# A change to a kernel

A Trainium2 kernel in raw Bass for eight cores. Each change is traced through the code before it is run; then its result is given, and at the end why.

## The inputs

From the reference program:

~~~python
kernel_name = 'mk_adaln_d1_jaxref_1024_9fa5e2'
~~~

The reference program's inputs, by name, type and shape, before any split over the cores:

~~~text
L0_attn_x: float32 [8, 4096, 1024]
L0_attn_ln_gamma: float32 [1024]
L0_attn_ln_beta: float32 [1024]
L0_attn_W_in: float32 [1024, 4096]
L0_attn_b_in: float32 [4096]
L0_attn_conv_w: float32 [4, 2048]
L0_attn_conv_b: float32 [2048]
L0_attn_W_x: float32 [2048, 96]
L0_attn_W_dt: float32 [64, 2048]
L0_attn_b_dt: float32 [2048]
L0_attn_A_log: float32 [2048, 16]
L0_attn_D: float32 [2048]
L0_attn_W_out: float32 [2048, 1024]
L0_attn_b_out: float32 [1024]
L0_ffn_w1: float32 [4096, 1024]
L0_ffn_b1: float32 [4096]
L0_ffn_w2: float32 [1024, 4096]
L0_ffn_b2: float32 [1024]
L0_c: float32 [8, 1024]
L0_wmod: float32 [1024, 6144]
~~~

## The kernel

This version passes the check below. Parts that the changes do not touch are left out, as marked.

~~~python
import contextlib
import numpy as np
import concourse.bass as bass
import concourse.mybir as mybir
from concourse.bass_utils import run_bass_kernel_spmd
from concourse.alu_op_type import AluOpType as OP
F32 = mybir.dt.float32
BF16 = mybir.dt.bfloat16
AF = mybir.ActivationFunctionType
MAGIC = float(3 * 2 ** 22)
L = 4096
DM = 1024
DI = 2048
NS = 16
DTR = 64
HID = 4096
# ... lines 17 to 48 stand in the diff
LOADS = {"in": G, "out": FT + 16 + 16, "rs": 16}
F0, W0, LN0 = {}, {}, {}
EMPTIED = ""
_w = _l = 0
for _p in ORDER:
    F0[_p], W0[_p], LN0[_p] = len(EMPTIED), _w, _l
    if _p[0] == "mod":
        EMPTIED += "A" * (16 if _p[1] == 0 else 32)
# ... lines 57 to 63 stand in the diff
EMPTIED_N = [emptied(_f) for _f in range(len(EMPTIED))]
# ... lines 65 to 71 stand in the diff
        return nc.dram_tensor(name, shape, F32, kind="ExternalInput").ap()
    def scratch(name, shape):
        return nc.dram_tensor(name, shape, BF16, kind="Internal").ap()
    xs = din("xs", [NSEC, 128, FT, SEC])
    win = din("win", [128, G * PAIR])
    Wx = din("Wx", [128, G * 128])
    Wdt = din("Wdt", [DTR, DI])
    A_log_t = din("A_log_t", [128, G * NS])
    D_diag = din("D_diag", [128, G * 128])
    W_out = din("W_out", [128, FT * G * 128])
# ... lines 82 to 95 left out
    outT = nc.dram_tensor("outT", [DM, L], F32, kind="ExternalOutput").ap()
    win_bf = scratch("win_bf", [128, G * PAIR])
    wout_bf = scratch("wout_bf", [128, FT * G * 128])
    w1q_bf = scratch("w1q_bf", [128, HT * FT * 128])
# ... lines 100 to 107 stand in the diff
    def sb(name, shape, dtype):
        return st.enter_context(nc.sbuf_tensor(name, shape, dtype))
    def ring(name, n, shape, dtype):
        return [sb(f"{name}{i}", shape, dtype) for i in range(n)]
# ... lines 112 to 116 left out
    c_A = sb("c_A", [128, G * NS], F32)
# ... lines 118 to 142 left out
    p_t = ring("p_t", 6, [128, FT], F32)
# ... lines 144 to 146 left out
    st_h = sb("st_h", [128, G * NS], F32)
    st_halo = ring("st_halo", 2, [128, G * 3], BF16)
# ... lines 149 to 164 left out
    r_sr = [b_s[:, 3072 + i * 512:3584 + i * 512] for i in range(2)]
    r_sp = [b_s[:, i * 1024:(i + 1) * 1024].bitcast(F32) for i in range(3)]
    b_dt = b_s[0:64, 4096:4608]
    b_B = b_s[0:16, 4608:5120]
    b_C = b_s[0:16, 5120:5632]
    r_xt = [b_s[:, i * 1024:(i + 1) * 1024].bitcast(F32) for i in range(3)]
    r_xqf = [b_s[:, 3072 + i * 1024:4096 + i * 1024].bitcast(F32) for i in range(3)]
    r_ot = [b_s[:, 5120 + i * 1024:6144 + i * 1024].bitcast(F32) for i in range(2)]
    r_w = ring("r_w", 3, [128, PAIR], BF16)
    r_g = ring("r_g", 2, [128, 4 * SS], BF16)
# ... lines 175 to 183 stand in the diff
    def sem(name):
# ... lines 185 to 191 stand in the diff
    s_pd = sem("s_pd")
    s_pl = sem("s_pl")
    s_pa = sem("s_pa")
# ... lines 195 to 213 left out
    s_srst = [sem(f"s_srst{i}") for i in range(2)]
    s_sust = sem("s_sust")
    s_xd = sem("s_xd")
    s_bcst = sem("s_bcst")
# ... lines 218 to 220 left out
    s_dlst = [sem(f"s_dlst{i}") for i in range(2)]
    s_dust = [sem(f"s_dust{i}") for i in range(2)]
# ... lines 223 to 231 left out
    s_g = [sem(f"s_g{i}") for i in range(2)]
    s_B = [sem(f"s_B{i}") for i in range(8)]
    s_C = [sem(f"s_C{i}") for i in range(8)]
# ... lines 235 to 237 left out
    s_st = sem("s_st")
# ... lines 239 to 241 left out
    s_yv = sem("s_yv")
    s_yg = sem("s_yg")
    s_ygst = [sem(f"s_ygst{i}") for i in range(2)]
    N_CONST = 10
    N_CAST = 5
    SUMS, PAIRS, XDBL, DTS = 0, 4, 4 + 3 * G, 5 + 3 * G
    OUTS, SUM3, W1S, W2S = 0, FT, FT + 2, FT + 2 + HT
# ... lines 249 to 255 stand in the diff
        elif p[0] == "in":
            eng.wait_ge(s_fill, F0[p] + PAIRS + 3 * j + 3)
        elif p[0] == "rs":
# ... lines 259 to 267 left out
    def wait_loaded(eng, wl):
        eng.wait_ge((s_wm if wl in MOD_LOADS else s_wl)[wl % 3], 16 * LOADED_N[wl])
    def wait_r1_free(eng, p):
        b = BEFORE[p]
        while b is not None and b[0] in ("mod", "rs"):
# ... lines 273 to 275 left out
        if b[0] == "in":
            eng.wait_ge(s_du, 8 * (b[1] + 1))
            eng.wait_ge(s_sust, 64 * (b[1] + 1))
        else:
            eng.wait_ge(s_fill, F0[b] + W2S + FT)
    def in_before(p):
        return sum(1 for q in ORDER[:ORDER.index(p)] if q[0] == "in")
    def out_before(p):
        return sum(1 for q in ORDER[:ORDER.index(p)] if q[0] == "out")
    def sp_program(sp):
        for dst, src in ((c_A, A_log_t), (c_gam, v_gamma), (c_bet, v_beta), (c_biu, v_b_in_u),
                         (c_44b, v_b_dt), (p_bout, v_b_out), (c_b1h, v_b1), (p_b2, v_b2), (p_vc, v_c),
                         (p_rows, v_rows)):
            sp.dma_start(out=dst[:], in_=src).then_inc(s_const, 16)
        def load_w(wl, src):
            if wl >= 3:
                wait_used(sp, wl - 3)
# ... lines 293 to 300 stand in the diff
                    sp.dma_start(out=r1f[:, q * 1024:(q + 1) * 1024],
# ... lines 302 to 339 stand in the diff
            if i < 16:
                if i == 0:
                    for k in range(2):
                        sp.wait_ge(s_pst[k], 16 * len(PIECES) // 2)
                load_w(W0[("rs", 0)] + i, w2q_bf[:, i * 2048:(i + 1) * 2048])
        def outp(s, i):
            p = ("out", s)
            if i == 0:
                wait_r1_free(sp, p)
# ... lines 349 to 355 stand in the diff
                                 in_=yg_hbm[s, :, 4 * q:4 * q + 4, :].rearrange("p g t -> p (g t)")
                                 ).then_inc(s_ygl, 16)
                sp.dma_start(out=b_t2[:], in_=t2_hbm[s]).then_inc(s_ygl, 16)
            if i < 16 and i % 2 == 0:
                load_w(W0[p] + i // 2, wout_bf[:, (i // 2) * 2048:(i // 2 + 1) * 2048])
# ... lines 361 to 368 left out
            if i in (22, 24, 26) or (39 <= i < 65 and i % 2 == 1):
# ... lines 370 to 373 left out
                load_w(W0[p] + FT + j, w1q_bf[:, j * 2048:(j + 1) * 2048])
            if i in (65, 67, 69) or (73 <= i < 99 and i % 2 == 1):
                j = (i - 65) // 2 if i < 70 else (i - 67) // 2
                load_w(W0[p] + FT + 16 + j, w2q_bf[:, j * 2048:(j + 1) * 2048])
# ... lines 378 to 382 left out
        def bg(p, i):
            if p[0] == "in":
                inp(p[1], i)
            elif p[0] == "out":
# ... lines 387 to 419 stand in the diff
            load_C(0, q)
# ... lines 421 to 441 stand in the diff
            if u < NU:
                for p, i in BESIDE[u]:
                    bg(p, i)
            k, r = divmod(u, PIECE_UNITS)
            if r == 0 and 1 <= k <= len(PIECES):
                nm, col = PIECES[k - 1]
                sp.wait_ge(s_pc, k)
                sp.dma_start(out=PREP_DST[nm][:, col * 1024:(col + 1) * 1024], in_=pr_b[(k - 1) % 2]
                             ).then_inc(s_pst[(k - 1) % 2], 16)
            if r == 0 and k < len(PIECES):
                nm, col = PIECES[k]
                sp.dma_start(out=pr_f, in_=PREP_SRC[nm][:, col * 1024:(col + 1) * 1024]).then_inc(s_pl, 16)
        for p in EPILOGUE:
            for i in range(phase_steps(p)):
# ... lines 456 to 458 left out
    def act_program(act):
        act.wait_ge(s_const, 16 * (N_CONST))
        act.activation(p_t[0][:], p_vc[:], AF.Tanh, scale=0.5).then_inc(s_aexp, 1)
        act.activation(st_h[:], c_A[:], AF.Exp).then_inc(s_aexp, 1)
        def mean(f, ln):
            act.wait_ge(s_fill, f + 1)
            act.activation(b_m[:], ps_w[f % 2][:], AF.Identity, scale=1.0 / DM)
            act.activation(b_v[:], ps_w[f % 2][:], AF.Square, scale=1.0 / DM).then_inc(s_evA, 1)
# ... lines 467 to 469 left out
        def rstd(ln):
            act.wait_ge(s_ln, 2 * ln + 1)
            act.activation(b_r[:], b_v[:], AF.Exp, scale=-0.5).then_inc(s_ln, 1)
        def mod(part, i):
            p = ("mod", part)
            n = 8 if part == 0 else 16
            if 7 <= i < 7 + n:
                for k in range(2):
# ... lines 478 to 480 left out
                    act.activation(b_modv[:, 16 * part + m:16 * part + m + 1], ps_w[f % 2][:, 0:1], AF.Identity,
                                   scale=0.5).then_inc(s_evA, 1)
        def inp(s, i):
# ... lines 484 to 486 left out
            if 3 <= i < 11:
                q, kind = divmod(i - 3, 2)
                src = r1f[:, q * 1024:(q + 1) * 1024]
                if kind == 0:
                    act.wait_ge(s_x, 64 * (s + 1))
                    act.activation(r2[:, q * 1024:(q + 1) * 1024], src, AF.Identity).then_inc(s_xb, 1)
                else:
                    if q == 0 and in_before(p) >= 1:
                        for k in range(2):
                            act.wait_ge(s_dlst[k], 16 * 4 * in_before(p))
                            act.wait_ge(s_dust[k], 16 * 4 * in_before(p))
# ... lines 498 to 534 left out
            if 35 <= i < 83 and (i - 35) % 3 == 0:
# ... lines 536 to 540 left out
                act.activation(r_uraw[j % 2], ps_w[f % 2][:], AF.Identity, bias=c_biu[:, j:j + 1]).then_inc(s_evA, 1)
            if 36 <= i < 84 and (i - 36) % 3 < 2:
# ... lines 543 to 548 left out
                act.activation(r_th[kind], ps_w[f % 2][:], AF.Tanh, scale=0.5).then_inc(s_th, 1)
            if i == 86:
                f = f0 + XDBL
                act.wait_ge(s_fill, f + 1)
                if in_before(p) >= 1:
                    act.wait_ge(s_bcst, 32 * in_before(p))
# ... lines 555 to 558 left out
                act.activation(b_C, ps_w[f % 2][96:112, :], AF.Identity, scale=0.5).then_inc(s_xd, 1)
                act.activation(b_dt, ps_w[f % 2][0:64, :], AF.Identity, scale=0.5).then_inc(s_evA, 1)
            if 88 <= i < 106:
                k = i - 90
                if 0 <= k < G:
                    act.wait_ge(s_sp, G * s + k + 1)
                    if k >= 4:
                        act.wait_ge(s_dlst[k // 2 % 2], 16 * (4 * s + k // 4))
# ... lines 567 to 570 left out
                if 0 <= k < G:
                    act.wait_ge(s_evA, EMPTIED_N[f0 + DTS + k])
                    act.activation(r_sp[k % 3], r_sp[k % 3], AF.Exp, scale=-1.0, bias=c_44[:]).then_inc(s_sp, 1)
# ... lines 574 to 581 left out
        def rs(i):
            if i >= 6 and i % 2 == 0 and i < 22:
# ... lines 584 to 586 left out
                act.activation(c_rs[:, m:m + 1], ps_w[f % 2][:, 0:1], AF.Identity).then_inc(s_evA, 1)
        def outp(s, i):
# ... lines 589 to 591 left out
            if 5 <= i < 21 and i % 2 == 1:
# ... lines 593 to 595 left out
                act.activation(r_xt[k % 3], r_xt[k % 3], AF.Identity, bias=c_gabo[:, m:m + 1]).then_inc(s_xc, 1)
            if 9 <= i < 22 and (i - 9) % 4 == 0:
                q = (i - 9) // 4
                act.wait_ge(s_evD, EMPTIED_N[f0 + 2 * q + 1])
                if q == 0:
                    for k in range(2):
                        act.wait_ge(s_dlst[k], 16 * 4 * in_before(p))
                        act.wait_ge(s_dust[k], 16 * 4 * in_before(p))
# ... lines 604 to 611 left out
            if 27 <= i < 37:
                k = i - 29
                if k >= 0:
                    act.wait_ge(s_cl, FT * s + k + 1)
                    act.activation(b_t2[:, k * SEC:(k + 1) * SEC], r_xqf[k % 3], AF.Identity, bias=c_nmagic[:]
                                   ).then_inc(s_xq, 1)
                k = i - 27
                if k < FT:
                    act.wait_ge(s_z, 2 * ln + 1 + k // 4)
                    if k == 0:
                        for h in range(2):
                            act.wait_ge(s_srst[h], 16 * 8 * in_before(p))
                        act.wait_ge(s_bcst, 32 * in_before(p))
# ... lines 625 to 628 left out
                    act.activation(r_xqf[k % 3], r2[:, k * SEC:(k + 1) * SEC], AF.Identity,
                                   scale=c_s16cb[:, k:k + 1], bias=c_b16sb[:, k:k + 1]).then_inc(s_af, 1)
            if 38 <= i < 70:
# ... lines 632 to 634 left out
                act.activation(b_u[:, k * SEC:(k + 1) * SEC], ps_w[f % 2][:], AF.Identity, scale=1.0 / 64.0,
                               bias=c_b1h[:, k:k + 1]).then_inc(s_evA, 1)
            if 73 <= i < 105 and i % 4 == 1:
# ... lines 638 to 641 left out
                act.activation(r_ot[m % 2], b_x1[:, m * SEC:(m + 1) * SEC], AF.Identity, bias=c_x1b[:, m:m + 1]
                               ).then_inc(s_x1c, 1)
        def bg(p, i):
# ... lines 645 to 648 left out
            elif p[0] == "rs":
                rs(i)
            else:
                mod(p[1], i)
        def decay(u):
            j, n = divmod(u, NS)
            g = j % G
            if n == 0:
# ... lines 657 to 663 stand in the diff
                bg(p, i)
        decay(0)
        for u in range(NU + 8):
            j, n = divmod(u, NS)
            if u + 1 < NU:
                decay(u + 1)
# ... lines 670 to 681 stand in the diff
            k, r = divmod(u, PIECE_UNITS)
            if k < len(PIECES):
                if r == 2:
                    act.wait_ge(s_pl, 16 * (k + 1))
                    act.activation(pr_f, pr_f, AF.Identity, scale=64.0, bias=c_magic[:]).then_inc(s_pa, 1)
                if r == 4:
# ... lines 688 to 690 left out
                    act.activation(pr_b[k % 2], pr_f, AF.Identity, bias=c_nmagic[:]).then_inc(s_pc, 1)
        for p in EPILOGUE:
            for i in range(phase_steps(p)):
                bg(p, i)
    def dve_program(dve):
# ... lines 696 to 703 left out
        dve.scalar_tensor_tensor(p_t[1][:], p_t[0][:], 1.0, p_vc[:], op0=OP.add, op1=OP.mult).then_inc(s_pd, 1)
        dve.wait_ge(s_pd, 1)
        dve.tensor_copy(p_scbf[:], p_t[1][:]).then_inc(s_pd, 1)
        dve.tensor_scalar(c_A[:], st_h[:], -1.0, None, op0=OP.mult).then_inc(s_cset, 1)
        dve.wait_ge(s_cset, 1)
        dve.memset(st_h[:], 0.0)
        dve.tensor_scalar(c_44b[:], c_44b[:], -1.0, 44.0, op0=OP.mult, op1=OP.add)
        dve.tensor_copy(c_rows[:], p_rows[:]).then_inc(s_pd, 1)
        dve.wait_ge(s_pd, 3)
        dve.tensor_tensor(p_rows[0:64, :], p_rows[0:64, :], c_rows[0:64, :], OP.subtract).then_inc(s_pd, 1)
# ... lines 714 to 716 left out
        dve.tensor_tensor(p_rows[0:32, :], p_rows[0:32, :], c_rows[0:32, :], OP.subtract).then_inc(s_pd, 1)
# ... lines 718 to 720 left out
        dve.tensor_scalar(c_eye4[:], c_eye[:], 4.0, None, op0=OP.mult).then_inc(s_cset, 1)
        def quant_bias(b, first):
            dve.tensor_scalar(b[:], b[:], 64.0, MAGIC, op0=OP.mult, op1=OP.add).then_inc(s_pd, 1)
            dve.wait_ge(s_pd, first + 1)
            dve.tensor_scalar(b[:], b[:], MAGIC - 128.0, MAGIC + 127.0, op0=OP.max, op1=OP.min).then_inc(s_pd, 1)
# ... lines 726 to 731 left out
        def diff(src, half):
            o = half * 4 * SEC
            dve.tensor_tensor(r2[:, o:o + 4 * SEC].rearrange("p (f t) -> p f t", t=SEC),
                              src[:, o:o + 4 * SEC].rearrange("p (f t) -> p f t", t=SEC),
                              b_m[:].unsqueeze(1).broadcast_to((128, 4, SEC)), OP.subtract).then_inc(s_d, 1)
        def norm(ln, half):
            o = half * 4 * SEC
            dve.wait_ge(s_ln, 2 * ln + 2)
            dve.wait_ge(s_d, 2 * ln + 1 + half)
            t = r2[:, o:o + 4 * SEC].rearrange("p (f t) -> p f t", t=SEC)
            dve.tensor_tensor(t, t, b_r[:].unsqueeze(1).broadcast_to((128, 4, SEC)), OP.mult).then_inc(s_z, 1)
        def inp(s, i):
# ... lines 744 to 746 left out
            if s == 0 and i == 2:
                wait_empty(dve, F0[("mod", 0)] + 15)
                dve.tensor_scalar(c_ca1[:], b_modv[:, FT:2 * FT], 1.0, None, op0=OP.add).then_inc(s_pd, 1)
# ... lines 750 to 762 left out
            if 37 <= i < 85 and (i - 37) % 3 < 2:
# ... lines 764 to 767 left out
                if kind == 0:
                    if k >= 2:
                        dve.wait_ge(s_srst[j % 2], 16 * (k // 2))
                    dst = r_sr[j % 2]
                else:
                    dst = r1[:, j * SEC:(j + 1) * SEC]
                dve.scalar_tensor_tensor(dst, r_th[kind], 1.0, ps_w[f % 2][:], op0=OP.add, op1=OP.mult
                                         ).then_inc(s_evD, 1)
            if 92 <= i < 108 and i % 2 == 0:
                k = (i - 92) // 2
                dve.wait_ge(s_dl, G * s + 2 * k + 2)
                if k >= 2:
                    dve.wait_ge(s_dust[k % 2], 16 * (4 * s + k // 2))
                o = (k % 2) * 2 * SEC
                dve.tensor_tensor(r3[:, 4 * SEC + o:4 * SEC + o + 2 * SEC], r3[:, o:o + 2 * SEC],
                                  r1[:, 2 * k * SEC:(2 * k + 2) * SEC], OP.mult).then_inc(s_du, 1)
        PD1 = 10
        def gate(dst, col, first):
            src = b_modv[:, col:col + FT]
            dve.tensor_scalar(p_t[2][:], src, -1.0, None, op0=OP.mult).then_inc(s_pd, 1)
            dve.wait_ge(s_pd, first + 1)
            dve.tensor_tensor(p_t[3][:], p_t[2][:], src, OP.max).then_inc(s_pd, 1)
            dve.wait_ge(s_pd, first + 2)
            dve.tensor_scalar(p_t[4][:], p_t[3][:], 0.25, None, op0=OP.max).then_inc(s_pd, 1)
            dve.tensor_scalar(p_t[5][:], src, 0.0, None, op0=OP.is_ge).then_inc(s_pd, 1)
            dve.wait_ge(s_pd, first + 4)
            dve.tensor_scalar(p_t[3][:], p_t[5][:], 2.0, -1.0, op0=OP.mult, op1=OP.add).then_inc(s_pd, 1)
            dve.wait_ge(s_pd, first + 5)
            dve.tensor_tensor(dst[:], p_t[4][:], p_t[3][:], OP.mult).then_inc(s_pd, 1)
            dve.wait_ge(s_pd, first + 6)
        def mod(part, i):
# ... lines 799 to 801 left out
            if i == 25:
                wait_empty(dve, F0[p] + 31)
                dve.tensor_scalar(c_b1h[:], c_b1h[:], MAGIC, 0.25, op0=OP.subtract, op1=OP.mult).then_inc(s_pd, 1)
# ... lines 805 to 818 left out
        def rs(i):
            if i == 22:
                wait_empty(dve, F0[("rs", 0)] + FT - 1)
# ... lines 822 to 825 left out
                dve.tensor_tensor(c_x1b[:], p_t[1][:], c_gb[:], OP.mult).then_inc(s_pd, 1)
        def outp(s, i):
# ... lines 828 to 830 left out
            if 6 <= i < 22 and i % 2 == 0:
# ... lines 832 to 840 left out
                dve.scalar_tensor_tensor(b_x1[:, m * SEC:(m + 1) * SEC], ps_w[f % 2][:], c_gaq[:, m:m + 1],
                                         r_xt[(FT * s + m) % 3], op0=OP.mult, op1=OP.add).then_inc(s_evD, 1)
# ... lines 843 to 848 left out
            if 28 <= i < 36:
                k = i - 28
                dve.wait_ge(s_af, FT * s + k + 1)
                dve.tensor_scalar(r_xqf[k % 3], r_xqf[k % 3], MAGIC - 128.0, MAGIC + 127.0, op0=OP.max, op1=OP.min
                                  ).then_inc(s_cl, 1)
            if 39 <= i < 71:
# ... lines 855 to 857 left out
                dve.tensor_scalar(t, t, 128.0, 255.0, op0=OP.max, op1=OP.min).then_inc(s_h, 1)
            if 75 <= i < 107 and i % 4 == 3:
# ... lines 860 to 863 left out
                dve.scalar_tensor_tensor(r_ot[m % 2], ps_w[f % 2][:], c_gbs[:, m:m + 1], r_ot[m % 2],
                                         op0=OP.mult, op1=OP.add).then_inc(s_evD, 1)
        def bg(p, i):
# ... lines 867 to 870 left out
            elif p[0] == "rs":
                rs(i)
            else:
                mod(p[1], i)
        def inject(u):
            j, n = divmod(u, NS)
            c, g = divmod(j, G)
# ... lines 878 to 887 stand in the diff
                bg(p, i)
        inject(0)
        for u in range(NU + 8):
            j, n = divmod(u, NS)
            if 1 <= u <= NU:
                for p, i in BESIDE[u - 1]:
                    bg(p, i)
            k, r = divmod(u, PIECE_UNITS)
            if k < len(PIECES) and r == 4:
                dve.wait_ge(s_pa, k + 1)
                dve.tensor_scalar(pr_f, pr_f, MAGIC - 128.0, MAGIC + 127.0, op0=OP.max, op1=OP.min
# ... lines 899 to 906 stand in the diff
                col = u % GU
                dve.wait_ge(s_dA, u + 1)
                dve.wait_ge(s_bt, u + 1)
                if u >= 3:
                    dve.wait_ge(s_tmp, u - 2)
                if 3 <= u < NU - GU + 3:
# ... lines 913 to 919 stand in the diff
                bg(p, i)
    def pe_program(pe):
        def open_bank(f):
# ... lines 923 to 925 left out
        def mod(part, i):
            p = ("mod", part)
            n = 8 if part == 0 else 16
            if 6 <= i < 6 + n:
                if part == 0 and i == 6:
                    pe.wait_ge(s_pd, 2)
                wl = W0[p] + i - 6
                wait_loaded(pe, wl)
                for k in range(2):
                    f = F0[p] + 2 * (i - 6) + k
                    bank = open_bank(f)
                    for t in range(FT):
                        mm = pe.matmul(bank[:, 0:1], r_w[wl % 3][:, (8 * k + t) * 128:(8 * k + t + 1) * 128],
# ... lines 939 to 946 left out
        def inp(s, i):
# ... lines 948 to 950 left out
            if 4 <= i < 12:
                q, kind = divmod(i - 4, 2)
# ... lines 953 to 960 left out
            if 17 <= i < 25:
                q, kind = divmod(i - 17, 2)
# ... lines 963 to 968 left out
                    pe.wait_ge(s_sq, 4 * ln + 4 + q + 1)
                    total(bank, r3, q)
            if 34 <= i < 82:
# ... lines 972 to 985 stand in the diff
                        mm = pe.matmul(bank[:], w[:, k * 128:(k + 1) * 128], r2[:, k * SEC:(k + 1) * SEC],
                                       start=(k == 0), stop=(k == FT - 1))
                elif kind == 1:
                    pe.matmul(bank[:], c_rows[:], c_sel[:, G + j:G + j + 1].broadcast_to((96, SEC)),
# ... lines 990 to 993 left out
                else:
                    wait_empty(pe, f - 2)
                    pe.matmul(bank[:], c_rows[:], c_sel[:, j:j + 1].broadcast_to((96, SEC)), start=True, stop=False)
# ... lines 997 to 1021 left out
        def rs(i):
            if 4 <= i < 20:
                q = i - 4
                m, half = divmod(q, 2)
                f = F0[("rs", 0)] + m
                wl = W0[("rs", 0)] + q
                wait_loaded(pe, wl)
                bank = open_bank(f) if half == 0 else ps_w[f % 2]
                for k in range(16):
                    mm = pe.matmul(bank[:, 0:1], r_w[wl % 3][:, k * 128:(k + 1) * 128], c_ones[:, 0:1],
# ... lines 1032 to 1034 left out
        def outp(s, i):
# ... lines 1036 to 1038 left out
            if 4 <= i < 20:
                m, half = divmod(i - 4, 2)
                f = f0 + m
                wl = W0[p] + m
                if half == 0:
                    if m == 0:
                        pe.wait_ge(s_ygl, 80 * (s + 1))
                    wait_loaded(pe, wl)
# ... lines 1047 to 1065 left out
            if 37 <= i < 69:
                k = i - 37
                f = f0 + W1S + k
                wl = W0[p] + FT + k // 2
                if k == 0:
                    pe.wait_ge(s_xq, FT * (s + 1))
                if k % 2 == 0:
                    wait_loaded(pe, wl)
                bank = open_bank(f)
                for t in range(FT):
                    mm = pe.matmul(bank[:], r_w[wl % 3][:, (k % 2 * 8 + t) * 128:(k % 2 * 8 + t + 1) * 128],
                                   b_t2[:, t * SEC:(t + 1) * SEC], start=(t == 0), stop=(t == FT - 1))
                mm.then_inc(s_fill, 1)
            if 71 <= i < 103:
                m, part = divmod(i - 71, 4)
                f = f0 + W2S + m
                wl = W0[p] + FT + 16 + 2 * m + part // 2
                if part % 2 == 0:
                    wait_loaded(pe, wl)
                if part == 0:
                    open_bank(f)
                for k in range(part * 8, part * 8 + 8):
                    if m == 0:
                        pe.wait_ge(s_h, HT * s + k + 1)
                    mm = pe.matmul(ps_w[f % 2][:], r_w[wl % 3][:, (k % 16) * 128:(k % 16 + 1) * 128],
# ... lines 1091 to 1095 left out
        def bg(p, i):
# ... lines 1097 to 1100 left out
            elif p[0] == "rs":
                rs(i)
            else:
                mod(p[1], i)
        for p in PROLOGUE:
            for i in range(phase_steps(p)):
                bg(p, i)
        for u in range(NU + 8):
            if 2 <= u < NU + 2:
                v = u - 2
                j, n = divmod(v, NS)
# ... lines 1112 to 1127 stand in the diff
                for p, i in BESIDE[u]:
                    bg(p, i)
        for p in EPILOGUE:
            for i in range(phase_steps(p)):
                bg(p, i)
    def pool_program(pool):
        def load_mod(j, wl):
            if wl >= 3:
                wait_used(pool, wl - 3)
            pool.dma_start(out=r_w[wl % 3][:, 0:2048], in_=wmod[:, j * 2048:(j + 1) * 2048]
# ... lines 1138 to 1169 stand in the diff
        block.scalar(act_program)
        block.vector(dve_program)
        block.tensor(pe_program)
        block.gpsimd(pool_program)
# ... lines 1174 to 1181 left out
def make_inputs(args):
    (x, ln_g, ln_b, W_in, b_in, conv_w, conv_b, W_x, W_dt, b_dt, A_log, Dv,
     W_out, b_out, w1, b1, w2, b2, c, wmod_w) = args
# ... lines 1185 to 1198 left out
    win_h = np.ascontiguousarray(np.concatenate([w_u, taps, w_r], axis=2).reshape(128, G * PAIR))
# ... lines 1200 to 1204 left out
    A_h = np.ascontiguousarray(
        A_log.reshape(G, 128, NS).transpose(1, 0, 2).reshape(128, G * NS).astype(f32))
    rows = np.concatenate([conv_b.reshape(G, 128), b_in[DI:].reshape(G, 128)]).astype(f32)
    shared = {
        "win": win_h, "Wx": Wx_h,
        "Wdt": np.ascontiguousarray(W_dt.astype(f32)),
        "A_log_t": A_h, "D_diag": np.ascontiguousarray(diagonals(Dv).reshape(128, G * 128)),
        "W_out": np.ascontiguousarray(tiles(W_out).reshape(128, -1)),
# ... lines 1213 to 1252 left out
~~~

## The check

Each version is built for the chip and then run in the instruction-level simulator with its race detector on. The run must end, and the outputs must be finite and agree with the reference within bounds. A version can fail by a data race, a semaphore race, a deadlock, NaN or inf, wrong values, a read of memory that it has not written, or a refusal by the build. The simulator fills memory that was never written with NaN and refuses most reads of bytes that still belong to an earlier tile.

## Change 1, to the kernel above

~~~diff
--- before.py
+++ after.py
@@ -17,32 +17,36 @@
 SEC = 512
 NSEC = L // SEC
 SS = 1024
-NSS = L // SS
+LENGTH = [512, 1024, 1024, 1024, 512]
+NCH = len(LENGTH)
+FIRST = [sum(LENGTH[:_c]) // SEC for _c in range(NCH)]
+CHUNK = [_c for _c in range(NCH) for _ in range(LENGTH[_c] // SEC)]
+BCOL = [512, 0, 0, 0, 0]
 G = DI // 128
 FT = DM // 128
 HT = HID // 128
 EPS = 1e-5
 PAIR = 2 * FT * 128 + 4 * 128
-NU = NSS * G * NS
+NU = NCH * G * NS
 GU = G * NS
 STEPS = {"mod": 0, "in": 108, "rs": 26, "out": 106}
 def phase_steps(p):
     if p[0] == "mod":
         return {0: 16, 1: 32}[p[1]]
     return STEPS[p[0]]
-PROLOGUE = [("mod", 0), ("in", 0), ("in", 1)]
-CHUNKS = [[("in", 2), ("in", 3), ("mod", 1), ("in", 4)],
-          [("in", 5), ("in", 6), ("rs", 0), ("out", 0)],
-          [("in", 7), ("out", 1), ("out", 2)],
-          [("out", 3), ("out", 4), ("out", 5)]]
-EPILOGUE = [("out", 6), ("out", 7)]
-ORDER = PROLOGUE + [p for c in CHUNKS for p in c] + EPILOGUE
+PROLOGUE = [("mod", 0), ("in", 0)]
+STRETCHES = [(GU, [("in", 1), ("in", 2)]),
+             (3 * GU, [("in", 3), ("in", 4), ("mod", 1), ("in", 5), ("rs", 0), ("out", 0), ("in", 6),
+                       ("out", 1), ("out", 2), ("in", 7), ("out", 3), ("out", 4)]),
+             (GU, [("out", 5), ("out", 6)])]
+EPILOGUE = [("out", 7)]
+ORDER = PROLOGUE + [p for _n, ps in STRETCHES for p in ps] + EPILOGUE
 BEFORE = {ORDER[i]: ORDER[i - 1] if i else None for i in range(len(ORDER))}
 BESIDE = []
-for _c in CHUNKS:
-    _all = [(p, i) for p in _c for i in range(phase_steps(p))]
-    for _u in range(GU):
-        BESIDE.append(_all[len(_all) * _u // GU:len(_all) * (_u + 1) // GU])
+for _n, _ps in STRETCHES:
+    _all = [(p, i) for p in _ps for i in range(phase_steps(p))]
+    for _u in range(_n):
+        BESIDE.append(_all[len(_all) * _u // _n:len(_all) * (_u + 1) // _n])
 FILLS = {"in": "AD" + "AD" + "ADD" * G + "A" + "A" * G,
          "out": "D" * FT + "AD" + "A" * HT + "D" * FT,
          "rs": "A" * FT}
@@ -57,7 +61,7 @@
         _w += 8 if _p[1] == 0 else 16
     else:
         EMPTIED += FILLS[_p[0]]
-        _w += LOADS[_p[0]]
+        _w += LOADS[_p[0]] if _p != ("in", 0) else 0
         _l += {"in": 2, "out": 1, "rs": 0}[_p[0]]
 def emptied(f):
     return EMPTIED[:f + 1].count(EMPTIED[f])
@@ -65,7 +69,7 @@
 MOD_LOADS = {W0[("mod", _k)] + _j for _k in range(2) for _j in range(8 + 8 * _k)}
 LOADED_N = [sum(1 for _v in range(_u % 3, _u + 1, 3) if (_v in MOD_LOADS) == (_u in MOD_LOADS)) for _u in range(_w)]
 PIECES = [("w1", j) for j in range(HT)] + [("w2", j) for j in range(HT)]
-PIECE_UNITS = 5
+PIECE_UNITS = 7
 def build_program():
     nc = bass.Bass("TRN2", target_bir_lowering=False)
     def din(name, shape):
@@ -100,8 +104,8 @@
     w2q_bf = scratch("w2q_bf", [128, FT * HT * 128])
     t2_hbm = scratch("t2_hbm", [NSEC, 128, FT * SEC])
     yg_hbm = scratch("yg_hbm", [NSEC, 128, G, SEC])
-    bc_hbm = scratch("bc_hbm", [NSS * 2, NS, SS])
-    g_hbm = scratch("g_hbm", [NSS, G, 128, 4, SS])
+    bc_hbm = [scratch(f"bc_hbm{c}", [2, NS, LENGTH[c]]) for c in range(NCH)]
+    g_hbm = [scratch(f"g_hbm{c}", [G, 128, 4, LENGTH[c]]) for c in range(NCH)]
     PREP_SRC = {"w1": w1T, "w2": w2T}
     PREP_DST = {"w1": w1q_bf, "w2": w2q_bf}
     st = contextlib.ExitStack()
@@ -175,9 +179,12 @@
     b_B16 = sb("b_B16", [128, NS * SS], BF16)
     b_C16 = sb("b_C16", [128, NS * SS], BF16)
     r_bt = ring("r_bt", 3, [128, SS], BF16)
-    r_h = ring("r_h", 3, [128, SS], F32)
+    b_h = sb("b_h", [128, 3 * SS], F32)
+    r_h = [b_h[:, i * SS:(i + 1) * SS] for i in range(3)]
     r_tmp = ring("r_tmp", 4, [128, SS], BF16)
     r_yg = ring("r_yg", 2, [128, SS], BF16)
+    w_in0 = ([b_B16[:, i * PAIR:(i + 1) * PAIR] for i in range(6)] + [b_C16[:, i * PAIR:(i + 1) * PAIR] for i in range(6)]
+             + [r_g[i][:, 0:PAIR] for i in range(2)] + [b_h[:].bitcast(BF16)[:, i * PAIR:(i + 1) * PAIR] for i in range(2)])
     ps_dA = [st.enter_context(nc.psum_tensor(f"ps_dA{i}", [128, SS], F32)) for i in range(2)]
     ps_y = st.enter_context(nc.psum_tensor("ps_y", [128, SS], F32))
     ps_w = [st.enter_context(nc.psum_tensor(f"ps_w{i}", [128, SEC], F32)) for i in range(2)]
@@ -185,7 +192,8 @@
         return st.enter_context(nc.semaphore(name))
     s_const = sem("s_const")
     s_cast = sem("s_cast")
-    s_win = [sem(f"s_win{i}") for i in range(4)]
+    s_win = [sem(f"s_win{i}") for i in range(G)]
+    s_winst = sem("s_winst")
     s_wo = sem("s_wo")
     s_cset = sem("s_cset")
     s_aexp = sem("s_aexp")
@@ -249,7 +257,7 @@
     def wait_empty(eng, f):
         eng.wait_ge(s_evA if EMPTIED[f] == "A" else s_evD, EMPTIED_N[f])
     def wait_used(eng, wl):
-        p = [q for q in ORDER if W0[q] <= wl][-1]
+        p = [q for q in ORDER if W0[q] <= wl and q != ("in", 0)][-1]
         j = wl - W0[p]
         if p[0] == "mod":
             eng.wait_ge(s_fill, F0[p] + 2 * j + 2)
@@ -293,8 +301,8 @@
             sp.dma_start(out=r_w[wl % 3][:, 0:src.shape[1]], in_=src).then_inc(s_wl[wl % 3], 16)
         def inp(s, i):
             p = ("in", s)
-            c, half = divmod(s, 2)
-            t0 = half * SEC
+            c = CHUNK[s]
+            t0 = (s - FIRST[c]) * SEC
             if i == 0:
                 wait_r1_free(sp, p)
                 for q in range(4):
@@ -302,38 +310,42 @@
                                  in_=xs[s, :, 2 * q:2 * q + 2, :].rearrange("p f t -> p (f t)")).then_inc(s_x, 16)
             if i in (10, 14, 18) or (37 <= i < 76 and (i - 28) % 3 == 0):
                 j = (i - 10) // 4 if i < 28 else (i - 28) // 3
-                if s == 0 and j % 4 == 0:
-                    sp.wait_ge(s_win[j // 4], 16)
-                load_w(W0[p] + j, win_bf[:, j * PAIR:(j + 1) * PAIR])
+                if s == 0:
+                    sp.wait_ge(s_win[j], 16)
+                    sp.dma_start(out=win_bf[:, j * PAIR:(j + 1) * PAIR], in_=w_in0[j]).then_inc(s_winst, 16)
+                else:
+                    if s == 1 and j == 0:
+                        sp.wait_ge(s_winst, 16 * G)
+                    load_w(W0[p] + j, win_bf[:, j * PAIR:(j + 1) * PAIR])
             if i == 23:
                 sp.wait_ge(s_t2, 4 * s + 4)
                 sp.dma_start(out=t2_hbm[s], in_=b_t2[:]).then_inc(s_t2st, 16)
             if 38 <= i < 86 and (i - 38) % 3 == 0:
                 j = (i - 38) // 3
                 sp.wait_ge(s_evD, EMPTIED_N[F0[p] + PAIRS + 3 * j + 1])
-                sp.dma_start(out=g_hbm[c, j, :, 3, t0:t0 + SEC], in_=r_sr[j % 2]).then_inc(s_srst[j % 2], 16)
+                sp.dma_start(out=g_hbm[c][j, :, 3, t0:t0 + SEC], in_=r_sr[j % 2]).then_inc(s_srst[j % 2], 16)
             if 48 <= i < 86 and (i - 48) % 12 == 0:
                 j = (i - 48) // 12
                 sp.wait_ge(s_evD, EMPTIED_N[F0[p] + PAIRS + 3 * (4 * j + 3) + 2])
-                sp.dma_start(out=g_hbm[c, 4 * j:4 * j + 4, :, 2, t0:t0 + SEC].rearrange("g p t -> p g t"),
+                sp.dma_start(out=g_hbm[c][4 * j:4 * j + 4, :, 2, t0:t0 + SEC].rearrange("g p t -> p g t"),
                              in_=r1[:, 4 * j * SEC:(4 * j + 4) * SEC].rearrange("p (g t) -> p g t", t=SEC)
                              ).then_inc(s_sust, 16)
             if i == 87:
                 sp.wait_ge(s_xd, s + 1)
-                sp.dma_start(out=bc_hbm[2 * c, :, t0:t0 + SEC], in_=b_B).then_inc(s_bcst, 16)
-                sp.dma_start(out=bc_hbm[2 * c + 1, :, t0:t0 + SEC], in_=b_C).then_inc(s_bcst, 16)
+                sp.dma_start(out=bc_hbm[c][0, :, t0:t0 + SEC], in_=b_B).then_inc(s_bcst, 16)
+                sp.dma_start(out=bc_hbm[c][1, :, t0:t0 + SEC], in_=b_C).then_inc(s_bcst, 16)
             if 92 <= i < 108 and i % 2 == 0:
                 k = (i - 92) // 2
                 sp.wait_ge(s_dl, G * s + 2 * k + 2)
                 o = (k % 2) * 2 * SEC
-                sp.dma_start(out=g_hbm[c, 2 * k:2 * k + 2, :, 0, t0:t0 + SEC].rearrange("g p t -> p g t"),
+                sp.dma_start(out=g_hbm[c][2 * k:2 * k + 2, :, 0, t0:t0 + SEC].rearrange("g p t -> p g t"),
                              in_=r3[:, o:o + 2 * SEC].rearrange("p (g t) -> p g t", t=SEC)
                              ).then_inc(s_dlst[k % 2], 16)
             if 93 <= i < 108 and i % 2 == 1:
                 k = (i - 93) // 2
                 sp.wait_ge(s_du, 8 * s + k + 1)
                 o = (4 + (k % 2) * 2) * SEC
-                sp.dma_start(out=g_hbm[c, 2 * k:2 * k + 2, :, 1, t0:t0 + SEC].rearrange("g p t -> p g t"),
+                sp.dma_start(out=g_hbm[c][2 * k:2 * k + 2, :, 1, t0:t0 + SEC].rearrange("g p t -> p g t"),
                              in_=r3[:, o:o + 2 * SEC].rearrange("p (g t) -> p g t", t=SEC)
                              ).then_inc(s_dust[k % 2], 16)
         def rs(i):
@@ -349,7 +361,7 @@
                 if s == 0:
                     sp.wait_ge(s_wo, 16)
                 for k in range(2):
-                    sp.wait_ge(s_ygst[k], 16 * (G // 2) * (s // 2 + 1))
+                    sp.wait_ge(s_ygst[k], 16 * (G // 2) * (CHUNK[s] + 1))
                 sp.wait_ge(s_t2st, 16 * in_before(p))
                 for q in range(4):
                     sp.dma_start(out=r1[:, q * 2048:(q + 1) * 2048],
@@ -387,33 +399,37 @@
                 outp(p[1], i)
             elif p[0] == "rs":
                 rs(i)
+        def load_BC(dst, row, c, q, t0, t1, done):
+            sp.dma_start(out=dst[:, 2 * q * SS:(2 * q + 2) * SS].rearrange("p (n t) -> p n t", t=SS)
+                         [:, :, BCOL[c] + t0:BCOL[c] + t1],
+                         in_=bc_hbm[c][row:row + 1, 2 * q:2 * q + 2, t0:t1].broadcast_to((128, 2, t1 - t0))
+                         ).then_inc(done[q], 16)
         def load_B(c, q):
             if c >= 1:
                 sp.wait_ge(s_bt, (c - 1) * GU + (G - 1) * NS + 2 * q + 2)
-            sp.dma_start(out=b_B16[:, q * 2 * SS:(q + 1) * 2 * SS],
-                         in_=bc_hbm[2 * c:2 * c + 1, 2 * q:2 * q + 2, :].rearrange("r n t -> r (n t)")
-                         .unsqueeze(1).broadcast_to((1, 128, 2 * SS))).then_inc(s_B[q], 16)
+            load_BC(b_B16, 0, c, q, SEC if c == 1 else 0, LENGTH[c], s_B)
         def load_C(c, q):
             if c >= 1:
                 sp.wait_ge(s_tmp, (c - 1) * GU + (G - 1) * NS + 2 * q + 2)
-            sp.dma_start(out=b_C16[:, q * 2 * SS:(q + 1) * 2 * SS],
-                         in_=bc_hbm[2 * c + 1:2 * c + 2, 2 * q:2 * q + 2, :].rearrange("r n t -> r (n t)")
-                         .unsqueeze(1).broadcast_to((1, 128, 2 * SS))).then_inc(s_C[q], 16)
+            load_BC(b_C16, 1, c, q, SEC if c == 1 else 0, LENGTH[c], s_C)
         def load_g(j):
             c, g = divmod(j, G)
             if g == 0:
-                sp.wait_ge(s_sust, 64 * 2 * (c + 1))
+                n = FIRST[c] + LENGTH[c] // SEC
+                sp.wait_ge(s_sust, 64 * n)
                 for k in range(2):
-                    sp.wait_ge(s_srst[k], 16 * 8 * 2 * (c + 1))
-                    sp.wait_ge(s_dlst[k], 16 * 4 * 2 * (c + 1))
-                    sp.wait_ge(s_dust[k], 16 * 4 * 2 * (c + 1))
+                    sp.wait_ge(s_srst[k], 16 * 8 * n)
+                    sp.wait_ge(s_dlst[k], 16 * 4 * n)
+                    sp.wait_ge(s_dust[k], 16 * 4 * n)
             if j >= 2:
                 sp.wait_ge(s_yg, j - 1)
-            sp.dma_start(out=r_g[j % 2][:], in_=g_hbm[c, g].rearrange("p k t -> p (k t)")).then_inc(s_g[j % 2], 16)
+            sp.dma_start(out=r_g[j % 2][:, 0:4 * LENGTH[c]], in_=g_hbm[c][g].rearrange("p k t -> p (k t)")
+                         ).then_inc(s_g[j % 2], 16)
         for p in PROLOGUE:
             for i in range(phase_steps(p)):
                 bg(p, i)
-        sp.wait_ge(s_bcst, 64)
+        sp.wait_ge(s_winst, 16 * G)
+        sp.wait_ge(s_bcst, 32)
         load_g(0)
         for q in range(8):
             load_B(0, q)
@@ -421,21 +437,26 @@
         for u in range(NU + 8):
             j, n = divmod(u, NS)
             c, g = divmod(j, G)
-            if n == 5 and j + 1 < NSS * G:
+            if n == 5 and j + 1 < NCH * G:
                 load_g(j + 1)
             if n == 6 and j >= 1:
                 cc, gg = divmod(j - 1, G)
                 sp.wait_ge(s_yg, j)
-                sp.dma_start(out=yg_hbm[2 * cc:2 * cc + 2, :, gg, :].rearrange("s p t -> p s t"),
-                             in_=r_yg[(j - 1) % 2][:].rearrange("p (s t) -> p s t", t=SEC)
+                sp.dma_start(out=yg_hbm[FIRST[cc]:FIRST[cc] + LENGTH[cc] // SEC, :, gg, :].rearrange("s p t -> p s t"),
+                             in_=r_yg[(j - 1) % 2][:, 0:LENGTH[cc]].rearrange("p (s t) -> p s t", t=SEC)
                              ).then_inc(s_ygst[(j - 1) % 2], 16)
-            if g == G - 1 and c + 1 < NSS and n >= 2 and n % 2 == 0:
+            if 160 <= u < 192 and u % 4 == 0:
+                if u == 160:
+                    sp.wait_ge(s_bcst, 64)
+                load_BC(b_B16, 0, 1, (u - 160) // 4, 0, SEC, s_B)
+                load_BC(b_C16, 1, 1, (u - 160) // 4, 0, SEC, s_C)
+            if g == G - 1 and c + 1 < NCH and n >= 2 and n % 2 == 0:
                 if n == 2:
-                    sp.wait_ge(s_bcst, 64 * (c + 2))
+                    sp.wait_ge(s_bcst, 32 * (FIRST[c + 1] + LENGTH[c + 1] // SEC))
                 load_B(c + 1, (n - 2) // 2)
                 if n >= 4:
                     load_C(c + 1, (n - 4) // 2)
-            if g == 0 and 1 <= c < NSS and n in (0, 2):
+            if g == 0 and 1 <= c < NCH and n in (0, 2):
                 if n == 0:
                     load_B(c, 7)
                 load_C(c, 6 + n // 2)
@@ -657,7 +678,8 @@
                 act.wait_ge(s_g[j % 2], 16 * (j // 2 + 1))
             if u >= 2:
                 act.wait_ge(s_scan, u - 1)
-            act.activation(ps_dA[u % 2][:], r_g[j % 2][:, 0:SS], AF.Exp, scale=c_A[:, g * NS + n:g * NS + n + 1]
+            t = LENGTH[j // G]
+            act.activation(ps_dA[u % 2][:, 0:t], r_g[j % 2][:, 0:t], AF.Exp, scale=c_A[:, g * NS + n:g * NS + n + 1]
                            ).then_inc(s_dA, 1)
         for p in PROLOGUE:
             for i in range(phase_steps(p)):
@@ -670,12 +692,13 @@
             if 1 <= u <= NU - GU:
                 k = (u - 1) % GU
                 act.wait_ge(s_scan, u)
-                act.activation(st_h[:, k:k + 1], r_h[(u - 1) % 3][:, SS - 1:SS], AF.Identity).then_inc(s_st, 1)
+                act.activation(st_h[:, k:k + 1], r_h[(u - 1) % 3][:, LENGTH[(u - 1) // GU] - 1:LENGTH[(u - 1) // GU]], AF.Identity).then_inc(s_st, 1)
             if n == 2 and j >= 1:
                 act.wait_ge(s_yD, j)
                 if j >= 3:
                     act.wait_ge(s_ygst[(j - 1) % 2], 16 * ((j - 1) // 2))
-                act.activation(r_yg[(j - 1) % 2][:], ps_y[:], AF.Identity).then_inc(s_yv, 1)
+                t = LENGTH[(j - 1) // G]
+                act.activation(r_yg[(j - 1) % 2][:, 0:t], ps_y[:, 0:t], AF.Identity).then_inc(s_yv, 1)
             if u < NU:
                 for p, i in BESIDE[u]:
                     bg(p, i)
@@ -878,10 +901,12 @@
             if n == 0:
                 dve.wait_ge(s_g[j % 2], 16 * (j // 2 + 1))
             if g == 0 and n % 2 == 0:
-                dve.wait_ge(s_B[n // 2], 16 * (c + 1))
+                dve.wait_ge(s_B[n // 2], 16 * (c + 1 + (c >= 1)))
             if u >= 3:
                 dve.wait_ge(s_scan, u - 2)
-            dve.tensor_tensor(r_bt[u % 3][:], r_g[j % 2][:, SS:2 * SS], b_B16[:, n * SS:(n + 1) * SS], OP.mult
+            t = LENGTH[c]
+            o = n * SS + BCOL[c]
+            dve.tensor_tensor(r_bt[u % 3][:, 0:t], r_g[j % 2][:, t:2 * t], b_B16[:, o:o + t], OP.mult
                               ).then_inc(s_bt, 1)
         for p in PROLOGUE:
             for i in range(phase_steps(p)):
@@ -899,8 +924,9 @@
                                   ).then_inc(s_pv, 1)
             if n == 4 and j >= 1:
                 dve.wait_ge(s_yv, j)
-                dve.tensor_tensor(r_yg[(j - 1) % 2][:], r_yg[(j - 1) % 2][:], r_g[(j - 1) % 2][:, 3 * SS:], OP.mult
-                                  ).then_inc(s_yg, 1)
+                t = LENGTH[(j - 1) // G]
+                dve.tensor_tensor(r_yg[(j - 1) % 2][:, 0:t], r_yg[(j - 1) % 2][:, 0:t],
+                                  r_g[(j - 1) % 2][:, 3 * t:4 * t], OP.mult).then_inc(s_yg, 1)
             if u + 1 < NU:
                 inject(u + 1)
             if u < NU:
@@ -913,7 +939,8 @@
                     dve.wait_ge(s_st, u - 2)
                 elif u >= NU - GU:
                     dve.wait_ge(s_st, u - GU + 1)
-                dve.tensor_tensor_scan(r_h[u % 3][:], ps_dA[u % 2][:], r_bt[u % 3][:], st_h[:, col:col + 1],
+                t = LENGTH[u // GU]
+                dve.tensor_tensor_scan(r_h[u % 3][:, 0:t], ps_dA[u % 2][:, 0:t], r_bt[u % 3][:, 0:t], st_h[:, col:col + 1],
                                        op0=OP.mult, op1=OP.add).then_inc(s_scan, 1)
         for p in EPILOGUE:
             for i in range(phase_steps(p)):
@@ -972,14 +999,17 @@
                 j, kind = divmod(i - 34, 3)
                 f = f0 + PAIRS + 3 * j + kind
                 wl = W0[p] + j
-                w = r_w[wl % 3]
+                w = w_in0[j] if s == 0 else r_w[wl % 3]
                 if j == 0 and kind == 0:
                     if s == 0:
                         pe.wait_ge(s_cast, 16 * N_CAST)
                         pe.wait_ge(s_cset, 2)
                     pe.wait_ge(s_xn, 4 * s + 4)
                 if kind == 0:
-                    wait_loaded(pe, wl)
+                    if s == 0:
+                        pe.wait_ge(s_win[j], 16)
+                    else:
+                        wait_loaded(pe, wl)
                 bank = open_bank(f)
                 if kind == 0:
                     for k in range(FT):
@@ -1112,16 +1142,17 @@
                 pe.wait_ge(s_tmp, v + 1)
                 if n == 0 and j >= 1:
                     pe.wait_ge(s_yv, j)
-                for hh in range(2):
+                t = LENGTH[j // G]
+                for hh in range(t // 512):
                     mm = pe.matmul(ps_y[:, hh * 512:(hh + 1) * 512], c_eye[:], r_tmp[v % 4][:, hh * 512:(hh + 1) * 512],
                                    start=(n == 0), stop=False)
                 mm.then_inc(s_ymm, 1)
                 if n == NS - 1:
                     g = j % G
                     pe.wait_ge(s_g[j % 2], 16 * (j // 2 + 1))
-                    for hh in range(2):
+                    for hh in range(t // 512):
                         mm = pe.matmul(ps_y[:, hh * 512:(hh + 1) * 512], c_Dd[:, g * 128:(g + 1) * 128],
-                                       r_g[j % 2][:, 2 * SS + hh * 512:2 * SS + (hh + 1) * 512],
+                                       r_g[j % 2][:, 2 * t + hh * 512:2 * t + (hh + 1) * 512],
                                        start=False, stop=True)
                     mm.then_inc(s_yD, 1)
             if u < NU:
@@ -1138,32 +1169,31 @@
                            ).then_inc(s_wm[wl % 3], 16)
         for dst, src in ((c_eye, eye), (c_sel, v_sel), (c_Wx, Wx), (c_Wdt, Wdt), (c_Dd, D_diag)):
             pool.dma_start(out=dst[:], in_=src).then_inc(s_cast, 16)
-        for j in range(3):
+        for j in range(8):
             load_mod(j, W0[("mod", 0)] + j)
-        for j in range(4):
-            pool.dma_start(out=win_bf[:, j * 4 * PAIR:(j + 1) * 4 * PAIR], in_=win[:, j * 4 * PAIR:(j + 1) * 4 * PAIR]
-                           ).then_inc(s_win[j], 16)
-            if j == 0:
-                for k in range(3, 8):
-                    load_mod(k, W0[("mod", 0)] + k)
-        pool.dma_start(out=wout_bf, in_=W_out).then_inc(s_wo, 16)
+        for j in range(G):
+            pool.dma_start(out=w_in0[j], in_=win[:, j * PAIR:(j + 1) * PAIR]).then_inc(s_win[j], 16)
         for u in range(NU + 8):
             if u < NU:
                 for p, i in BESIDE[u]:
                     if p == ("mod", 1) and (i < 3 or 7 <= i < 20):
                         k = i if i < 3 else i - 4
                         load_mod(8 + k, W0[p] + k)
+            if u == GU:
+                pool.dma_start(out=wout_bf, in_=W_out).then_inc(s_wo, 16)
             if 1 <= u <= NU:
                 v = u - 1
                 j, n = divmod(v, NS)
                 c, g = divmod(j, G)
                 if g == 0 and n % 2 == 0:
-                    pool.wait_ge(s_C[n // 2], 16 * (c + 1))
+                    pool.wait_ge(s_C[n // 2], 16 * (c + 1 + (c >= 1)))
                 if v >= 4:
                     pool.wait_ge(s_ymm, v - 3)
                 pool.wait_ge(s_scan, v + 1)
                 pool.wait_ge(s_bt, min(u + 2, NU))
-                pool.tensor_tensor(r_tmp[v % 4][:], r_h[v % 3][:], b_C16[:, n * SS:(n + 1) * SS], OP.mult
+                t = LENGTH[c]
+                o = n * SS + BCOL[c]
+                pool.tensor_tensor(r_tmp[v % 4][:, 0:t], r_h[v % 3][:, 0:t], b_C16[:, o:o + t], OP.mult
                                    ).then_inc(s_tmp, 1)
     with st, nc.Block() as block:
         block.sync(sp_program)
~~~

### Trace

1. Hunks in order.
 - Constants: `NSS` goes. `LENGTH = [512, 1024, 1024, 1024, 512]` gives NCH = 5, FIRST = [0,1,3,5,7], CHUNK = [0,1,1,2,2,3,3,4], NU = 5·256 = 1280. `CHUNKS` becomes `STRETCHES`, and the prologue loses ("in", 1).
 - Numbering: `_w` gains nothing for ("in", 0). PIECE_UNITS becomes 7.
 - Scratch: `bc_hbm` and `g_hbm` become lists per chunk.
 - SBUF: `r_h` becomes views of `b_h`. `w_in0` is sixteen views over b_B16, b_C16, r_g and b_h.
 - Semaphores: `s_win` has G entries and `s_winst` is new.
 - `wait_used` skips ("in", 0).
 - SP `inp`: section 0 stores `w_in0` to `win_bf`, and indices go per chunk.
 - SP `outp`: `CHUNK[s] + 1`.
 - SP loads: `load_BC`, `load_g` counts, prologue waits, the u = 160..191 loads, and the `s_bcst` counts.
 - ACT, DVE, PE and Pool: widths `t`, BCOL offsets, s_B/s_C counts with `(c >= 1)`. PE reads `w_in0` for s == 0. Pool loads eight mods, sixteen `w_in0` pieces, and `wout_bf` at u = GU.

2. Extents of `w_in0`. PAIR = 2·8·128 + 512 = 2560. Six pieces take 15360 of the 16384 columns of b_B16, and likewise of b_C16. r_g has 4096 columns. b_h as BF16 has 6144 columns, and two pieces take 5120. The total is 6+6+2+2 = 16 = G. The loads cast F32 to BF16 from the Pool queue; the Trainium skill's DMA page gives casting to exactly that queue. Legal.

3. Are `w_in0` bytes overwritten too early? Pool's loads increment `s_win[j]`; PE waits `pe.wait_ge(s_win[j], 16)`, and SP waits the same before its store. Before load_g(0), SP waits `s_winst, 16 * G` and `s_bcst, 32`. The latter needs `s_xd`, which ACT raises after `s_fill` reaches f + 1 at XDBL, behind all PAIRS matmuls on PE. So both readers have finished before b_B16, b_C16 or r_g is reloaded. The first scan into b_h waits `s_dA`, and ACT's decay waits `s_g`, behind the same point. Ordered.

4. Weight numbering. mod 0 has loads 0..7, W0[("in",0)] = 8 and W0[("in",1)] = 8. For wl = 8, `wait_used(sp, 5)` finds mod 0, j = 5. For wl = 11 it looks up 8, and the last match in `ORDER` gives ("in",1), j = 0. LOADED_N counts the loads that exist. Consistent.

5. B and C counts. Chunk 0 fills columns 512..1023 of each 1024-column slot with one increment per `s_B[q]`. Chunk 1 needs columns 0..511 from u = 160..188 and 512..1023 from load_B(1), making 16·3, which matches `c + 1 + (c >= 1)`. Could the u = 160 increments meet chunk 0's waits for 16? Those waits end near u = 15, and SP at u = 150 has passed `s_yg` ≥ 9, which follows them through `s_yv`, `s_yD` and `s_tmp`. Fine. `sp.wait_ge(s_bcst, 64)` at u = 160 needs ("in",1) step 87, item 87; 216·160//256 = 135 items are behind SP, so it can pass.

6. Now the moved dependence: chunk 1 needs sections 1 and 2, and section 2 is produced beside chunk 0. Does SP reach its stores before it waits on them? The first stretch holds 2·108 = 216 items over 256 units, sliced by `_all[len(_all) * _u // _n:len(_all) * (_u + 1) // _n]`. Item 108 + i is ("in",2) step i.
 Within each u, SP runs the `n == 5` load first and `bg(p, i)` for BESIDE[u] after it.

7. The `s_bcst` wait at u = 242 (g = 15, n = 2) asks 32·(FIRST[1] + 2) = 96. Section 2's step 87 is item 195. Items before u = 242 number 216·242//256 = 52272//256 = 204, so items 0..203 are issued. That wait is satisfiable.

8. `load_g(j + 1)` at `n == 5` with j = 15 is u = 245. It calls load_g(16): c = 1, g = 0, n = FIRST[1] + 1024//512 = 3. It waits s_sust ≥ 192, s_srst[k] ≥ 384, and s_dlst[k] and s_dust[k] ≥ 16·4·3 = 192.
 Items behind SP are 216·245//256 = 52920//256 = 206, so 0..205; the last is ("in",2) step 97.
 s_sust stores are at steps 48, 60, 72, 84, all issued. s_srst stores run to step 83, all issued.
 s_dlst stores are `if 92 <= i < 108 and i % 2 == 0`, k = (i − 92)//2. With steps up to 97, k = 0, 1, 2 are issued; k = 3..7 at steps 98..106 are not. s_dlst[0] has 64 + 64 from sections 0 and 1 plus 32 from k = 0 and 2, which is 160, below 192.
 s_dust stores at odd steps 93..107 have also stopped at k = 2.

9. Can anything else raise s_dlst[0]? The printed increments are only `.then_inc(s_dlst[k % 2], 16)` in SP's own `inp`, and ACT's waits `16 * 4 * in_before(p)` agree with four per section per index. The missing stores, steps 100 and 104 for k = 4 and 6, are items 208 and 212, which lie in BESIDE units 246 and after on the same SP stream (208: 216·247//256 = 208, so unit 247). SP therefore waits at u = 245 for DMAs that it issues only later in its own program. No timing changes this.

10. Was this slack present before? The earlier schedule put in 2 and in 3 first in a stretch with mod 1 and in 4 behind them, so both ended well before u = 245. The new first stretch ends in 2 exactly at unit 255.

11. Later boundaries. Chunk 2's load at u = 501 is 245 units into the second stretch: 1128·245//768 = 359 items, past in 3 and in 4 (216). Chunk 3 at offset 501: 735 items, and in 6 ends at 108·4 + 32 + 26 + 106 = 596. Chunk 4 at offset 757: 1111, and in 7 ends at 916. Only the first boundary is short.

12. Consequence. DVE at u = 255 does inject(256), which waits `s_g[0]` ≥ 16·9, raised by load_g(16), and never proceeds; ACT's decay(256) stops likewise.

13. Weighing. Widths, `w_in0` reuse and the B/C counts close on printed waits. The stop at u = 245 is certain on every schedule and lies in one queue's own order. Nothing before it was found to race or to read unwritten bytes. The forecast is a hang: SP waits for `s_dlst[0]` ≥ 192 ahead of its own stores.

Verdict before the run: it deadlocks (chance of passing: 3 in 100).

### Result

The version deadlocked.

~~~text
DeadlockException: Deadlock detected!
simulate(): machine quiescent with 5 timeline(s) still parked — deadlock:
  Core 0: SP waits for an instruction of its own.
  Core 0: SP is stuck at I-592 (EventSemaphore, just after kernel.py:348): s_dlst0 (Sem157) is 160 and must be >= 192. SP I-613 (DMACopy, kernel.py:341) would add 16, but comes 21 instructions after this wait, on the same engine; 21 more instructions would add to it.
  Core 0: PL is stuck at I-39842 (EventSemaphore, just before kernel.py:1196): s_bt (Sem191) is 250 and must be >= 251. DVE I-14223 (TensorTensor, kernel.py:909) would add 1, but comes 3 instructions after I-14220, where DVE is stuck; 1029 more instructions would add to it.
  Core 0: ACT is stuck at I-4910 (EventSemaphore, just before kernel.py:590): s_dlst1 (Sem158) is 144 and must be >= 160. SP I-600 (DMACopy, kernel.py:341) would add 16, but comes 8 instructions after I-592, where SP is stuck; 22 more instructions would add to it.
  Core 0: DVE is stuck at I-14220 (EventSemaphore, just before kernel.py:923): s_pa (Sem124) is 35 and must be >= 36. ACT I-4918 (Activation, kernel.py:709) would add 1, but comes 8 instructions after I-4910, where ACT is stuck; 28 more instructions would add to it.
  Core 0: PE is stuck at I-25904 (EventSemaphore, just before kernel.py:1051): s_evA (Sem130) is 117 and must be >= 118. ACT I-4916 (Activation, kernel.py:601) would add 1, but comes 6 instructions after I-4910, where ACT is stuck; 482 more instructions would add to it.
~~~

## Trying a fix

Steps 8 and 9 found it: SP's I-592 needs s_dlst0 at 192 but has 160, ahead of its own I-613. Section 2 must end before u = 245. The same slip: ("out", 5) step 0, u = 1025, needs s_ygst[1] at 512, completed by SP's store at u = 1030.

~~~diff
--- before.py
+++ after.py
@@ -36,8 +36,8 @@
     return STEPS[p[0]]
 PROLOGUE = [("mod", 0), ("in", 0)]
-STRETCHES = [(GU, [("in", 1), ("in", 2)]),
-             (3 * GU, [("in", 3), ("in", 4), ("mod", 1), ("in", 5), ("rs", 0), ("out", 0), ("in", 6),
+STRETCHES = [(GU - 16, [("in", 1), ("in", 2)]),
+             (3 * GU + 32, [("in", 3), ("in", 4), ("mod", 1), ("in", 5), ("rs", 0), ("out", 0), ("in", 6),
                        ("out", 1), ("out", 2), ("in", 7), ("out", 3), ("out", 4)]),
-             (GU, [("out", 5), ("out", 6)])]
+             (GU - 16, [("out", 5), ("out", 6)])]
 EPILOGUE = [("out", 7)]
 ORDER = PROLOGUE + [p for _n, ps in STRETCHES for p in ps] + EPILOGUE
~~~

The lengths 240 + 800 + 240 still total NU. Section 2 ends in unit 239, before load_g(16); ("out", 5) starts at 1041, after the store at 1030. Later boundaries keep slack: 368, 728 and 1089 items against 216, 596 and 916. ("rs", 0) starts near 492, after the last piece's store at 448. The phase order is unchanged. The risk is a race or wrong value that the deadlock hid, or a constraint in a left-out line; success looks likelier. Chance of passing: 82 in 100.

The patched version passed the check.

The run passed, so both stops are gone in the simulator; the patched version was not run on a chip. The patch cures the self-wait by issuing section 2's stores before `load_g(16)` and adds no wait. It gives up the even split at `GU`: sections 1 and 2 together have 16 units fewer, ("out", 5) starts 16 units later, and ("out", 6) starts 8 units later. The ("out", 5) shift was tested only together with the first one, so the run does not prove it alone.

## Why change 1 failed

The rule comes from the code: a wait in a queue can never be met by increments that the same queue issues after it. Here both the input stores and the loads that wait for them lie on SP. A chip would hang too.

In the kernel before the change, chunk 1's sections 2 and 3 were the first 216 of 356 items in 256 units, so their stores were issued long before the boundary load.

The same rule holds for output phases: one that opens with a wait on a chunk's `s_ygst` must come after SP's store of that chunk's last piece, which trails the chunk by several units. Before the change no output phase of a chunk opened a stretch right behind that chunk. This second fault is shown by the code; no run stopped at it.

The trace in hindsight. The forecast of a deadlock was right. Steps 6 to 9 decided it, with the arithmetic that the message bears out.

Step 12 is false: "DVE at u = 255 does inject(256)". DVE parks earlier, at u = 249, on `s_pa` ≥ 36 (piece 35, r = 4). "ACT's decay(256) stops likewise" is also wrong: ACT parks at u = 247 in section 2's step 100, on `s_dlst[1]` ≥ 160 with 144 (k = 10).

Step 11 is false: "Only the first boundary is short." Its load counts are right, but out 5's `s_ygst` wait at u = 1025 precedes SP's own store at u = 1030. The patched version does not have that fault.

The patched version, which leaves the `w_in0` reuse and the B/C counts untouched, supports steps 3 and 5 in the simulator.

To carry over. When background phases are redistributed over a queue's main loop, compute for each wait in that queue, input loads and output phases alike, which of its own increments are issued before it, at every chunk boundary.
